# A change to a kernel

A Trainium2 kernel in Tile. Each change is traced through the code before it is run; then its result is given, and at the end why.

## The inputs

From the reference program:

~~~python
kernel_name = 'mk_xattn_seq_d1_seqx_r2_d3dc25'
_drawn_inputs = setup_inputs
def setup_inputs(seed: int=0):
    np.random.seed(seed)
    _w = jnp.asarray
    def _rec_inputs():
        import jax
        import jax.numpy as jnp
        _rk = jax.random.key(seed)
        x = -0.0003929 + 0.9999 * jax.random.normal(jax.random.fold_in(_rk, 1), (8, 512, 1024), jnp.float32)
        _lenS = 512 - jax.random.randint(jax.random.fold_in(_rk, 7), (8,), 0, max(1, 512 // 4) + 1, jnp.int32)
        _lenS2 = 512 - jax.random.randint(jax.random.fold_in(_rk, 8), (8,), 0, max(1, 512 // 4) + 1, jnp.int32)
        _ctx_2048P = jax.random.normal(jax.random.fold_in(_rk, 11), (8, 16, 1024), jnp.float32)
        _ctx_2048c = jax.random.dirichlet(jax.random.fold_in(_rk, 511), 0.3 * jnp.ones((16,), jnp.float32), (8, 512))
        _ctx_2048t = jnp.einsum('bsk,bkd->bsd', _ctx_2048c, _ctx_2048P)
        _ctx_2048t = _ctx_2048t * jax.lax.rsqrt(jnp.mean(jnp.square(_ctx_2048t)) + 1e-12) * 0.953939
        ctx_2048 = 2.81802e-05 + 1.00001 * (_ctx_2048t + 0.3 * jax.random.normal(jax.random.fold_in(_rk, 611), (8, 512, 1024), jnp.float32))
        return (x, ctx_2048)
    x, ctx_2048 = _rec_inputs()
    def _L0_xattn_setup():
        import jax, jax.numpy as jnp
        import numpy as np
        B, C1, C2, N = (8, 512, 512, 1024)
        D = C2 // 8
        key = jax.random.key(seed)
        ks = jax.random.split(key, 8)
        s1 = 1.0 / np.sqrt(C1)
        s2 = 1.0 / np.sqrt(C2)
        return {'x1': jax.random.normal(ks[0], (B, C1, N), jnp.float32), 'x2': jax.random.normal(ks[1], (B, C2, N), jnp.float32), 'Wq': jax.random.uniform(ks[2], (D, C1), jnp.float32, -s1, s1), 'bq': jax.random.uniform(ks[3], (D,), jnp.float32, -s1, s1), 'Wk': jax.random.uniform(ks[4], (D, C2), jnp.float32, -s2, s2), 'bk': jax.random.uniform(ks[5], (D,), jnp.float32, -s2, s2), 'Wv': jax.random.uniform(ks[6], (C1, C2), jnp.float32, -s2, s2), 'bv': jax.random.uniform(ks[7], (C1,), jnp.float32, -s2, s2)}
    _L0_xattn_all = _L0_xattn_setup()
    _L0_xattn_in = {k: v for k, v in _L0_xattn_all.items() if k in ('Wq', 'bq', 'Wk', 'bk', 'Wv', 'bv')}
    del _L0_xattn_all
    return {'x': x, 'ctx_2048': ctx_2048, 'L0_xattn_Wq': _L0_xattn_in['Wq'], 'L0_xattn_bq': _L0_xattn_in['bq'], 'L0_xattn_Wk': _L0_xattn_in['Wk'], 'L0_xattn_bk': _L0_xattn_in['bk'], 'L0_xattn_Wv': _L0_xattn_in['Wv'], 'L0_xattn_bv': _L0_xattn_in['bv']}
def setup_inputs(seed=0):
    import zlib
    import numpy as np
    out = dict(_drawn_inputs(seed))
    spreads = {}
    factors = {'L0_xattn_bq': 2.746, 'L0_xattn_bk': 8.0}
    for name, (base, spread) in spreads.items():
        noise = np.random.default_rng([zlib.crc32(name.encode()), seed]).standard_normal(out[name].shape)
        drawn = base * np.exp(spread * noise) if base else spread * noise
        out[name] = jnp.asarray(drawn.astype(out[name].dtype))
    for name, factor in factors.items():
        out[name] = (out[name] * factor).astype(out[name].dtype)
    return out
~~~

## The kernel

This version passes the check below. Parts that the changes do not touch are left out, as marked.

~~~python
from contextlib import ExitStack
import concourse.bass as bass
import concourse.tile as tile
from concourse import mybir
from concourse.bass import ts
from concourse.bass_isa import ReduceOp
from concourse._compat import with_exitstack
F32 = mybir.dt.float32
AF = mybir.ActivationFunctionType
ALU = mybir.AluOpType
@with_exitstack
def kernel_body(
    ctx: ExitStack,
    tc: tile.TileContext,
    x1: bass.AP,
    x2: bass.AP,
    x2T: bass.AP,
    x1h: bass.AP,
    x2h: bass.AP,
    wqk: bass.AP,
    wvT: bass.AP,
    out: bass.AP,
):
    nc = tc.nc
    P = 128
    B, C, N = x1.shape
    D = 64
    CT = C // P
    H = 512
    MH = N // P // 2
    WARM = 7
    lo, hi = slice(0, D), slice(D, 2 * D)
    const = ctx.enter_context(tc.tile_pool(name="const", bufs=1))
    sb = ctx.enter_context(tc.tile_pool(name="sb", bufs=1))
    dram = ctx.enter_context(
        tc.tile_pool(name="dram", bufs=2, space=bass.MemoryType.DRAM)
    )
    ps_s = ctx.enter_context(
        tc.tile_pool(name="ps_s", bufs=4, space=bass.MemoryType.PSUM)
    )
    ps_a = ctx.enter_context(
        tc.tile_pool(name="ps_a", bufs=1, space=bass.MemoryType.PSUM)
    )
    wqk_sb = const.tile([P, 2, wqk.shape[2]], F32, name="wqk_sb")
# ... lines 45 to 47 left out
    w = {
        k: const.tile([P, 2, C // 2], F32, name=f"w_{k}")
        for k in ("11", "12", "21", "22", "S1", "S2", "S4")
    }
    def load_values():
        for r in range(2):
            for k in range(2):
                nc.sync.dma_start(w[f"{r + 1}{k + 1}"], wvT[r, k])
    def left_sums(a, *ks):
        for k in ks:
            if k == "S3":
                nc.vector.tensor_tensor(a["21"], a["11"], a["21"], ALU.subtract)
                a["S3"] = a["21"]
            elif k == "S4":
                nc.vector.tensor_tensor(a[k], a["12"], a["S2"], ALU.subtract)
            else:
                x, y = {"S1": ("21", "22"), "S2": ("11", "S1")}[k]
                nc.vector.tensor_tensor(a[k], a[x], a[y], ALU.subtract)
    def value_sums(*ks):
        for k in ks:
            out, x, y, op = {
                "S1": ("S1", "21", "22", ALU.add),
                "S2": ("S2", "S1", "11", ALU.subtract),
                "S3": ("21", "11", "21", ALU.subtract),
                "S4": ("S4", "12", "S2", ALU.subtract),
            }[k]
            nc.vector.tensor_tensor(w[out], w[x], w[y], op)
        w["S3"] = w["21"]
    class Batch:
        def __init__(self, b):
            self.b = b
            self.a, self.e, self.t, self.y, self.o = {}, {}, {}, {}, {}
            self.mx, self.top, self.den, self.few, self.rden, self.row = {}, {}, {}, {}, {}, {}
            self.tmp, self.bank = {}, {}
            self.inner = {}
            self.six = 2 <= b < B - 2
            self.one = b >= 1
    def load_x(s, x):
        s.x = sb.tile([P, CT, N], F32, tag="x", name=f"x_{s.b}_{x.tensor.name}")
        for c in range(CT):
            nc.sync.dma_start(s.x[:, c, :], x[s.b, ts(c, P), :])
    def load_a(s, *ks):
        for k in ks:
            s.a[k] = sb.tile(
                [P, MH, C // 2], F32, tag=f"a{k}", name=f"a{k}_{s.b}", bufs=1 + (k[0] == "2")
            )
            nc.sync.dma_start(s.a[k], x2T[s.b, int(k[0]) - 1, int(k[1]) - 1])
    def sum_a(s, *ks):
        for k in ks:
            if k != "S3":
                s.a[k] = sb.tile([P, MH, C // 2], F32, tag=f"a{k}", name=f"a{k}_{s.b}")
        left_sums(s.a, *ks)
    def copied_s4(s):
        s.a["S4"] = sb.tile([P, MH, C // 2], F32, tag="aS4", name=f"aS4_{s.b}")
        nc.scalar.mul(s.a["S4"], s.a["S2"], -1.0)
    def add_s4(s):
        nc.gpsimd.dma_start(s.a["S4"], x2T[s.b, 0, 1], accum_op=ALU.add)
    def begin_s1(s):
        s.a["S1"] = sb.tile([P, MH, C // 2], F32, tag="aS1", name=f"aS1_{s.b}")
        nc.scalar.mul(s.a["S1"], s.a["22"], -1.0)
    def end_s1(s):
        nc.gpsimd.dma_start(s.a["S1"], x2T[s.b, 1, 0], accum_op=ALU.add)
    def negate(s, k):
        if k == "S2":
            s.a[k] = sb.tile([P, MH, C // 2], F32, tag="aS2", name=f"aS2_{s.b}")
        else:
            s.a[k] = s.a["21"]
        nc.scalar.mul(s.a[k], s.a["S1" if k == "S2" else "21"], -1.0)
    def add_11(s, k):
        nc.gpsimd.dma_start(s.a[k], x2T[s.b, 0, 0], accum_op=ALU.add)
    def project(s, nm, w_sb, bank=None):
        if bank:
            ps = ps_a.tile([P, H], F32, tag=bank, name=f"ps_{nm}_{s.b}")
        else:
            ps = ps_s.tile([P, H], F32, tag="s", name=f"ps_{nm}_{s.b}")
        for c in range(CT):
            for h, r in ((0, lo), (1, hi)):
                nc.tensor.matmul(
                    ps[r, :],
                    w_sb[:, c, :],
                    s.x[:, c, ts(h, H)],
                    start=(c == 0),
                    stop=(c == CT - 1),
                )
        return ps
    def queries(s, bank=None):
        ps = project(s, "q", wq_sb, bank)
        s.q = sb.tile([P, N], F32, tag="q", name=f"q_{s.b}", bufs=2)
        def evict():
            halves = ((0, lo, hi), (1, hi, lo))
            for h, r, o in halves:
                nc.scalar.activation(
                    s.q[r, ts(h, H)], ps[r, :], AF.Identity, bias=bq_sb[r, :]
                )
            for h, r, o in halves:
                nc.sync.dma_start(s.q[o, ts(h, H)], s.q[r, ts(h, H)])
        return evict
    def keys(s, bank=None):
        ps = project(s, "k", wk_sb, bank)
        s.k = sb.tile([P, H], F32, tag="k", name=f"k_{s.b}")
        nc.scalar.activation(s.k, ps, AF.Identity, bias=bk_sb)
    def scores(s, h, i, bank=None, parts=(slice(0, 512),)):
        if i == 0:
            s.e[h] = sb.tile([P, 2, MH, H], F32, tag=f"e{h}", name=f"e_{s.b}_{h}")
        e = s.e[h]
        name = f"{s.b}_{h}_{i}"
        ps = [
            ps_a.tile([P, H], F32, tag=f"{bank}{g}", name=f"ps_s{bank}{g}_{name}")
            if bank else ps_s.tile([P, H], F32, tag="s", name=f"ps_s{g}_{name}")
            for g in range(2)
        ]
        def score(n):
            for g, r in ((0, lo), (1, hi)):
                nc.tensor.matmul(
                    ps[g][:, n], s.k[r, ts(i, P)], s.q[r, ts(h, H)][:, n], start=True, stop=True
                )
        for n in parts:
            score(n)
        def copy(*halves):
            for g in halves or range(2):
                nc.scalar.copy(e[:, g, i, :], ps[g])
        copy.ps, copy.score = ps, score
        return copy
    def fold(s, h, i, kind, op):
        e = s.e[h]
        if i == 1:
            tag = "u6" if (kind, s.b, h) == ("sum", 0, 0) else "fold"
            s.mx[h] = sb.tile([P, 2, H], F32, tag=tag, name=f"{kind}_{s.b}_{h}")
        f = s.mx[h]
        nc.vector.tensor_tensor(f, e[:, :, 0, :] if i == 1 else f, e[:, :, i, :], op)
    def folds(s, h, kind, op, to=MH):
        for i in range(1, to):
            fold(s, h, i, kind, op)
            yield
    def fold_halves(s, h, op):
        f = s.mx[h]
        nc.vector.tensor_tensor(f[:, 0, :], f[:, 0, :], f[:, 1, :], op)
    def highest(s, h, halves=True):
        if halves:
            fold_halves(s, h, ALU.max)
        s.top[h] = sb.tile([P, H], F32, tag="top", name=f"top_{s.b}_{h}", bufs=2)
        nc.gpsimd.partition_all_reduce(s.top[h], s.mx[h][:, 0, :], P, ReduceOp.max)
    def total(s, h):
        fold_halves(s, h, ALU.add)
        reduce_total(s, h)
    def total_0(s):
        s.mx[0] = f = sb.tile([P, 2, H], F32, tag="fold", name=f"sum_{s.b}_0")
        x, y = (s.inner[i, "m"].rearrange("q z k (p f) -> q z k p f", p=D) for i in (1, 2))
        nc.vector.tensor_tensor(f.rearrange("q k (p z f) -> q z k p f", p=D, z=2), x, y, ALU.add)
        fold_halves(s, 0, ALU.add)
        s.den[0] = sb.tile([P, H], F32, tag="den", name=f"den_{s.b}_0", bufs=2)
        nc.gpsimd.partition_all_reduce(s.den[0], f[:, 0, :], P, ReduceOp.add)
        s.few[0] = sb.tile([D, 2, H // P], F32, tag="fews", name=f"fews_{s.b}", bufs=2)
        nc.gpsimd.dma_start(
            s.few[0].rearrange("p z f -> p (z f)"), s.den[0][0:1, :].rearrange("o (p f) -> o p f", p=D)
        )
    def sum_1(s):
        t = s.t["T3"]
        s.mx[1] = sb.tile([P, 2, H], F32, tag="fold", name=f"sum_{s.b}_1")
        nc.vector.tensor_tensor(s.mx[1], t[:, 0:2, :], t[:, 2:4, :], ALU.add)
        fold_halves(s, 1, ALU.add)
    def total_1(s):
        sum_1(s)
        reduce_total(s, 1)
    def reduce_total(s, h):
        s.den[h] = sb.tile([P, H], F32, tag="den", name=f"den_{s.b}_{h}", bufs=2)
        nc.gpsimd.partition_all_reduce(s.den[h], s.mx[h][:, 0, :], P, ReduceOp.add)
        s.few[h] = sb.tile([P, H // P], F32, tag="few", name=f"few_{s.b}_{h}", bufs=2)
        nc.gpsimd.dma_start(
            s.few[h], s.den[h][0:1, :].rearrange("o (p f) -> o p f", p=P)
        )
    def invert(s, h):
        few = s.few[h]
        s.row[h] = row = dram.tile([1, H], F32, tag="row", name=f"row_{s.b}_{h}")
        to = row.rearrange("o (p f) -> (o p) f", p=P)
        if h == 0 and s.b:
            nc.vector.tensor_tensor(few[:, 0, :], few[:, 0, :], few[:, 1, :], ALU.add)
            to = row.rearrange("o (z p f) -> (o p) z f", z=2, p=D)
        nc.vector.reciprocal(few, few)
        nc.gpsimd.dma_start(to, few)
    def spread(s, h):
        s.rden[h] = s.den[h]
        queue = nc.sync if s.b >= B - 2 else nc.gpsimd
        queue.dma_start(s.rden[h], s.row[h].broadcast_to([P, H]))
    def shares(s, h):
        invert(s, h)
        spread(s, h)
    def first_exponentials(s, g, i):
        e = s.e[0][:, g, i, :]
        nc.vector.tensor_tensor(e, e, s.top[0], ALU.subtract)
        nc.scalar.activation(e, e, AF.Exp)
    def lower(s, h, i):
        e = s.e[h][:, :, i, :]
        top = s.top[h].unsqueeze(1).to_broadcast([P, 2, H])
        nc.vector.tensor_tensor(e, e, top, ALU.subtract)
    def lowers(s, h, of, to):
        for i in range(of, to):
            lower(s, h, i)
            yield
    def exponential(s, h, i):
        e = s.e[h][:, :, i, :]
        nc.scalar.activation(e, e, AF.Exp)
    def exponentials(s, h, i):
        lower(s, h, i)
        exponential(s, h, i)
    def right_sums(t, k):
        x, y = {"T1": ("12", "11"), "T2": ("T1", "22"), "T3": ("22", "12")}[k]
        nc.vector.tensor_tensor(t[k], t[x], t[y], ALU.subtract if k == "T1" else ALU.add)
    def open_t(s):
        for n in ("T1", "T2"):
            s.t[n] = sb.tile([P, MH, H], F32, tag=f"e{n}", name=f"e{n}_{s.b}")
        e0, e1 = s.e[0], s.e[1]
        s.t |= {"11": e0[:, 0], "12": e1[:, 0], "21": e0[:, 1], "22": e1[:, 1]}
        s.t["T3"] = s.t["12"]
    def copy_t4(s, parts=(0, 2)):
        if parts[0] == 0:
            s.t["T4"] = sb.tile([P, MH, H], F32, tag="eT4", name=f"eT4_{s.b}")
        t4 = s.t["T4"]
        for i in parts:
            nc.scalar.mul(t4[:, i : i + 2, :], s.t["21"][:, i : i + 2, :], -1.0)
    def add_t4(s):
        t4 = s.t["T4"]
        for i in (0, 2):
            nc.gpsimd.dma_start(t4[:, i : i + 2, :], s.t["T2"][:, i : i + 2, :], accum_op=ALU.add)
    def sum_t3(s, i):
        t3 = s.t["T3"][:, i : i + 2, :]
        nc.gpsimd.dma_start(t3, s.t["22"][:, i : i + 2, :], accum_op=ALU.add)
    def copy_u6(s, j):
        if j == 0:
            s.tmp[6] = sb.tile([P, 2, H], F32, tag="u6", name=f"uy6_{s.b}")
        nc.scalar.copy(s.tmp[6][:, j, :], s.bank["a", j])
    def copy_u1(s, j):
        if j == 0:
            s.tmp[1] = sb.tile([P, 2, H], F32, tag="y22" if s.six else "yT1", name=f"uy1_{s.b}")
        nc.scalar.copy(s.tmp[1][:, j, :], s.bank["a", j])
    def sum_e(s, *ks):
        order = [(k, i) for i in (0, 2) for k in ks]
        for k, i in order if s.b == 0 else sorted(order):
            right_sums({n: v[:, i : i + 2, :] for n, v in s.t.items()}, k)
    def half_sums(s, part, *ks):
        for k in ks:
            right_sums({n: v[:, part, :] for n, v in s.t.items()}, k)
    def parts_6(s, k0):
        def part(j, k):
            nc.tensor.matmul(
                s.bank["a", j], s.a["S2"][:, k, ts(j, P)], s.t["T2"][:, k, :], start=False, stop=False, skip_group_check=True
            )
        if k0 == 0:
# ... lines 296 to 299 left out
        s.tmp[6] = sb.tile([P, 2, H], F32, tag="u6", name=f"uy6_{s.b}")
# ... lines 301 to 304 left out
    def keys_parts(s):
        ps = ps_s.tile([P, H], F32, tag="s", name=f"ps_k_{s.b}")
        s.k = sb.tile([P, H], F32, tag="k", name=f"k_{s.b}")
        def add(*tiles):
            for c in tiles:
                for h, r in ((0, lo), (1, hi)):
                    nc.tensor.matmul(
                        ps[r, :], wk_sb[:, c, :], s.x[:, c, ts(h, H)], start=(c == 0), stop=(c == CT - 1)
                    )
            if c == CT - 1:
                nc.scalar.activation(s.k, ps, AF.Identity, bias=bk_sb)
        return add
    def sum_y(s, k):
        y = s.y
        if k == "T2":
            for n in ("T1", "T2", "T4"):
                y[n] = sb.tile([P, 2, H], F32, tag=f"y{n}", name=f"y{n}_{s.b}")
            nc.vector.tensor_tensor(y["T2"], y["11"], y["T3"], ALU.add)
        else:
            nc.vector.tensor_tensor(y[k], y["22" if k == "T1" else "21"], y["T2"], ALU.subtract)
    def copy_yt4(s):
        nc.scalar.mul(s.y["T4"], s.y["T2"], -1.0)
    HALVES = left, right = slice(0, H // 2), slice(H // 2, H)
    MULT = {
# ... lines 329 to 336 left out
    def o_bank(s, bank):
        return {"a": "c", "c": "a"}[bank] if s.b == B - 1 else bank
    def multiply(s, stage, i, left, right, n_k, hook=None, rows=range(2)):
        ka, kb, bank, opens = MULT[i]
# ... lines 341 to 345 left out
        for j in rows:
            if opens:
                s.bank[bank, j] = ps_a.tile(
# ... lines 349 to 360 left out
            if i in (1, 6, 5):
                if j == 0:
                    s.tmp[i] = sb.tile([P, 2, H], F32, tag=f"u{i}", name=f"u{stage}{i}_{s.b}")
# ... lines 364 to 366 left out
    def multiply_o1(s):
        for j in range(2):
            s.bank["p", j] = ps = ps_s.tile([P, H], F32, tag="s", name=f"ps_o1{j}_{s.b}")
            for k in range(2):
                nc.tensor.matmul(
                    ps, w["11"][:, k, ts(j, P)], s.y["11"][:, k, :], start=k == 0, stop=False, skip_group_check=True
                )
            s.bank["a", j] = a = ps_a.tile([P, H], F32, tag=f"a{j}", name=f"ps_oa{j}_{s.b}_1")
            nc.scalar.copy(a, ps)
    LEFT = (
# ... lines 377 to 381 left out
    def weave(*streams):
        streams = list(streams)
        while streams:
            for stream in list(streams):
                if next(stream, "end") == "end":
                    streams.remove(stream)
    def singly(*operations):
        for operation in operations:
            operation()
            yield
    def in_turn(*streams):
        for stream in streams:
            yield from stream
    LEFT_SUM = (
# ... lines 396 to 400 left out
    def left_stream(s, i, x, tag):
        v = {f"{p + 1}{q + 1}": x[:, ts(q, MH // 2), ts(p, P)] for p in range(2) for q in range(2)}
        sums = sb.tile([P, 4, MH // 2, P], F32, tag=tag, name=f"aI{i}_{s.b}")
        s.inner[i] = v
        for z, (k, x, y, op) in enumerate(LEFT_SUM if i in (1, 2) else LEFT):
            v[k] = sums[:, z]
            nc.vector.tensor_tensor(v[k], v[x], v[y], op)
            yield
    def inner_left(s, i, x, tag):
        weave(left_stream(s, i, x, tag))
    def right_stream(s, i, x, *tags):
        half = x.shape[1] // 2
        v = {f"{q + 1}{r + 1}": x[:, ts(q, half), ts(r, H // 2)] for q in range(2) for r in range(2)}
        last = 4 // len(tags)
        shape = [P, last, half, H // 2]
        sums = [sb.tile(shape, F32, tag=t, name=f"eI{i}{t}_{s.b}") for t in tags]
        if i in (1, 2):
            for z, k in enumerate(("T1", "T2", "T4", "T3")):
                v[k] = sums[z // last][:, z % last]
            s.inner[i, "t"], s.inner[i, "m"] = v, sums[-1][:, last - 2 : last]
            for k, x, y, op in (
                ("T3", "22", "12", ALU.add),
                ("T2", "T3", "11", ALU.subtract),
                ("T1", "12", "11", ALU.subtract),
                ("T4", "21", "T2", ALU.subtract),
            ):
                nc.vector.tensor_tensor(v[k], v[x], v[y], op)
                yield
            return
        both, t2, t4 = sums[0][:, 0:2], sums[-1][:, last - 2], sums[-1][:, last - 1]
        part = x.rearrange("p (q k) (r n) -> p q k r n", q=2, r=2)
        nc.vector.tensor_tensor(
            both, part[:, :, :, 1, :], part[:, 0].rearrange("p k r n -> p r k n"), ALU.subtract
        )
        s.inner[i, "t"] = v | {"T1": both[:, 0], "T3": both[:, 1], "T2": t2, "T4": t4}
        yield
        nc.vector.tensor_tensor(t2, both[:, 0], v["22"], ALU.subtract)
        yield
        nc.vector.tensor_tensor(t4, v["21"], t2, ALU.add)
        yield
    def inner_right(s, i, x, *tags):
        weave(right_stream(s, i, x, *tags))
# ... lines 443 to 456 left out
    def inner_parts(s, i):
        ks = ("third", "chain") if i in ((1, 6, 7) if s.six else (2, 7)) else ("chain", "third")
        of = {k: ps_s.tile([P, H], F32, tag="s", name=f"ps_i{i}{k}_{s.b}")[:, left] for k in ks}
        return of["chain"], of["third"]
    def left_values(i, k):
        x = w[k]
        inner_w[i] = v = {f"{p + 1}{q + 1}": x[:, q : q + 1, ts(p, P)] for p in range(2) for q in range(2)}
        sums = const.tile([P, 4, 1, P], F32, name=f"w_I{k}")
        for z, (k, x, y, op) in enumerate(LEFT):
            v[k] = sums[:, z]
            nc.vector.tensor_tensor(v[k], v[x], v[y], op)
            yield
# ... lines 469 to 472 left out
    def multiply_573(s):
        s.inner["o7"], s.inner["o3"] = inner_w["o7"], inner_w["o3"]
        a = [ps_a.tile([P, H], F32, tag=f"a{j}", name=f"ps_oa{j}_{s.b}_7") for j in range(2)]
        chain, third = inner_parts(s, "o7")
        d = [ps_s.tile([P, H], F32, tag="s", name=f"ps_od{j}_{s.b}_3") for j in range(2)]
        for j in range(2):
            s.bank["a", j], s.bank["d", j] = a[j], d[j]
        v = sb.tile([P, H], F32, tag="top", name=f"vo73_{s.b}", bufs=2)
        v7, v3, copy = v[:, left], v[:, right], nc.scalar.copy
        u5 = s.tmp[5] = sb.tile([P, 2, H], F32, tag="u5", name=f"uo5_{s.b}")
        a0, a1, d0, d1 = ([x[:, left], x[:, right]] for x in (*a, *d))
# ... lines 484 to 499 left out
        def add_v(k, v):
            r, h = int(k[0]) - 1, int(k[1]) - 1
            x = s.x[:, 2 * r + 1, ts(h, H)].rearrange("p (a n) -> p a n", a=2)
            nc.vector.tensor_tensor(x, x, v.unsqueeze(1).to_broadcast([P, 2, H // 2]), ALU.add)
        for x in ORDER573:
# ... lines 505 to 519 left out
            elif x[0] == 4:
                part, k = divmod(x[1], 2)
                if x[1] == 2:
                    s.bank["last"] = last = ps_a.tile([P, H], F32, tag="c0", name="ps_last")
# ... lines 524 to 555 left out
    def multiply_all_573(s, hook):
        s.inner["o7"], s.inner["o3"] = inner_w["o7"], inner_w["o3"]
        c0, c1 = (ps_a.tile([P, H], F32, tag=f"c{j}", name=f"ps_oc{j}_{s.b}_7") for j in range(2))
        chain, third = inner_parts(s, "o7")
        d0, d1 = (ps_s.tile([P, H], F32, tag="s", name=f"ps_od{j}_{s.b}_3") for j in range(2))
        s.bank["c", 0], s.bank["c", 1], s.bank["d", 0], s.bank["d", 1] = c0, c1, d0, d1
        v = sb.tile([P, H], F32, tag="top", name=f"vo73_{s.b}", bufs=2)
        v7, v3, copy = v[:, left], v[:, right], nc.scalar.copy
        u5 = s.tmp[5] = sb.tile([P, 2, H], F32, tag="u5", name=f"uo5_{s.b}")
        steps = {
            (7, 1): (chain, True, [(c0[:, left], chain)]),
            (7, 7): (third, True, [(v7, third)]),
            (7, 6): (chain, False, [(c1[:, left], chain)]),
            (7, 2): (c0[:, left], False, []),
            (7, 5): (chain, False, [(c0[:, right], chain)]),
            (7, 4): (c1[:, left], False, [(c1[:, right], chain)]),
            (7, 3): (c0[:, right], False, []),
            (3, 7): (d1[:, left], True, []),
            (3, 1): (d1[:, right], False, [(d0[:, left], d1[:, right]), (v3, d1[:, left])]),
            (3, 6): (d1[:, right], False, [(d1[:, left], d1[:, right])]),
            (3, 2): (d0[:, left], False, []),
            (3, 5): (d1[:, right], False, [(d0[:, right], d1[:, right])]),
            (3, 4): (d1[:, left], False, []),
            (3, 3): (d0[:, right], False, []),
        }
        for i, z in ORDER_573:
            if i == 5:
                j, k = divmod(z, 2)
                ps = s.bank["a", j]
                nc.tensor.matmul(
                    ps, w["S1"][:, k, ts(j, P)], s.y["T1"][:, k, :], start=False, stop=k == 1, skip_group_check=True
                )
                if k == 1:
                    copy(u5[:, j, :], ps)
                continue
            ps, opens, copies = steps[i, z]
            inner_product(s, f"o{i}", z, ps, opens)
            for o, of in copies:
                copy(o, of)
            if (i, z) in ((7, 7), (3, 1)):
                hook(i == 3)
        def complete(b, v):
            b = b.rearrange("p (a n) -> p a n", a=2)
            nc.vector.tensor_tensor(b, b, v.unsqueeze(1).to_broadcast([P, 2, H // 2]), ALU.add)
        return lambda: complete(c1, v7), lambda: complete(d1, v3)
    def join_3(s):
        t = sb.tile([P, 2, H], F32, tag="y22", name=f"uo3_{s.b}")
        for j in range(2):
            nc.scalar.copy(t[:, j, :], s.bank["d", j])
        nc.gpsimd.dma_start(s.r12, t, accum_op=ALU.add)
    def multiply_57(s, hook):
        s.inner["o7"] = inner_w["o7"]
        on, fresh = o_bank(s, "a"), o_bank(s, "c")
        bank = [ps_a.tile([P, H], F32, tag=f"{fresh}{j}", name=f"ps_o{fresh}{j}_{s.b}_7") for j in range(2)]
        s.bank[fresh, 0], s.bank[fresh, 1] = b0, b1 = bank
        chain, third = inner_parts(s, "o7")
        if s.one:
            v = sb.tile([P, H], F32, tag="top", name=f"vo7_{s.b}", bufs=2)[:, left]
        else:
            v = sb.tile([P, 2, H], F32, tag="aI3", name=f"vo7_{s.b}")[:, 0, left]
        s.tmp[5] = sb.tile([P, 2, H], F32, tag="u5", name=f"uo5_{s.b}")
        def plain(i, j, *ks):
            ps, (ka, kb) = s.bank[on, j], (("S1", "T1"), ("S4", "22"))[i == 3]
            for k in ks:
                nc.tensor.matmul(
                    ps,
                    w[ka][:, k, ts(j, P)],
                    s.y[kb][:, k, :],
                    start=False,
                    stop=i == 3 and k == 1,
                    skip_group_check=True,
                )
            if i == 5 and 1 in ks:
                nc.scalar.copy(s.tmp[5][:, j, :], ps)
        plain(5, 0, 0, 1)
        inner_product(s, "o7", 1, chain, True, b0[:, left])
        inner_product(s, "o7", 7, third, True, v)
        hook(0)
        plain(5, 1, 0)
        inner_product(s, "o7", 6, chain, False, b1[:, left])
        hook(1)
        inner_product(s, "o7", 2, b0[:, left], False)
        plain(5, 1, 1)
        inner_product(s, "o7", 5, chain, False, b0[:, right])
        inner_product(s, "o7", 4, b1[:, left], False)
        nc.scalar.copy(b1[:, right], chain)
        plain(3, 0, 0)
        inner_product(s, "o7", 3, b0[:, right], False)
        plain(3, 0, 1)
        plain(3, 1, 0, 1)
        def complete():
            b = b1.rearrange("p (a n) -> p a n", a=2)
            nc.vector.tensor_tensor(b, b, v.unsqueeze(1).to_broadcast([P, 2, H // 2]), ALU.add)
        return complete
    def multiply_seeded(s, i, v_tag, hooks={}, bank=None):
        bank = bank or MULT[i][2]
        def fresh(j):
            s.bank[bank, j] = ps = ps_a.tile(
                [P, H], F32, tag=f"{bank}{j}", name=f"ps_y{bank}{j}_{s.b}_{i}"
            )
            return ps
        b0 = fresh(0)
        chain, third = inner_parts(s, i)
        if v_tag == "top" or s.b == B - 1 and v_tag == "r":
            v = sb.tile([P, H], F32, tag="top", name=f"v{i}_{s.b}", bufs=2)[:, left]
        else:
            v = sb.tile([P, 2, H], F32, tag=v_tag, name=f"v{i}_{s.b}")[:, 0, left]
        seeded = s.six and i == 5
        if seeded:
            nc.scalar.copy(third, s.v6)
        def step(z, ps, opens, out=None, of=None):
            inner_product(s, i, z, ps, opens)
            if out is not None:
                nc.scalar.copy(out, of)
            if z in hooks:
                hooks[z]()
        step(1, chain, True, b0[:, left], chain)
        step(7, third, not seeded, v, third)
        if s.six and i == 6:
            s.v6 = v
        b1 = fresh(1)
        step(6, chain, False, b1[:, left], chain)
        step(2, b0[:, left], False)
        step(5, chain, False, b0[:, right], chain)
        step(4, b1[:, left], False, b1[:, right], chain)
        step(3, b0[:, right], False)
        def complete(b1=b1):
            b = b1.rearrange("p (a n) -> p a n", a=2)
            nc.vector.tensor_tensor(b, b, v.unsqueeze(1).to_broadcast([P, 2, H // 2]), ALU.add)
        return complete
# ... lines 686 to 697 left out
    def multiply_41(s):
        s.inner["o1"] = inner_w["o1"]
        last = s.b == B - 1
        *inner, four0, four1 = (
            ps_s.tile([P, H], F32, tag="s", name=f"ps_i4{k}_{s.b}")
# ... lines 703 to 705 left out
        c, a = (
            [ps_a.tile([P, H], F32, tag=f"{k}{j}", name=f"ps_o{k}{j}_{s.b}_1") for j in range(2)] for k in (to, grow)
# ... lines 708 to 710 left out
        if last:
            v = sb.tile([P, H], F32, tag="top", name=f"v41_{s.b}", bufs=2)
        else:
            v = sb.tile([P, 2, H], F32, tag="r", name=f"v41_{s.b}")[:, 0]
# ... lines 715 to 746 left out
        def complete(b1, v):
            b = b1.rearrange("p (a n) -> p a n", a=2)
            nc.vector.tensor_tensor(b, b, v.unsqueeze(1).to_broadcast([P, 2, H // 2]), ALU.add)
# ... lines 750 to 770 left out
    def join_67(s):
        nc.vector.tensor_tensor(s.tmp[6], s.tmp[6], s.tmp[7], ALU.add)
    def copy_7(s, j):
        if j == 0:
            s.tmp[7] = sb.tile([P, 2, H], F32, tag="u1", name=f"uy7_{s.b}")
        nc.scalar.mul(s.tmp[7][:, j, :], s.bank["c", j], -1.0)
    def evict_t3(s):
        s.y["T3"] = y = sb.tile([P, 2, H], F32, tag="y12", name=f"yT3_{s.b}")
        for j in range(2):
            nc.vector.tensor_tensor(
                y[:, j, :], s.tmp[7][:, j, :], s.bank["c", j], ALU.subtract
            )
    def scale_y(s, *ks):
        for k in ks:
            rden = s.rden[k in ("T3", "22")].unsqueeze(1).to_broadcast([P, 2, H])
            nc.vector.tensor_tensor(s.y[k], s.y[k], rden, ALU.mult)
    RESULT = {"11": ("c", 1), "22": ("c", 5), "12": ("a", None), "21": ("c", 6)}
    def evict_y(s, k):
        bank, add = RESULT[k]
        if k == "21" and s.one:
            bank = "four"
        if k == "22":
            bank, add = "a", 6
        s.y[k] = y = sb.tile([P, 2, H], F32, tag=f"y{k}", name=f"y{k}_{s.b}")
        for j in (1, 0) if bank == "four" else range(2):
            if k == "21":
                nc.vector.tensor_tensor(y[:, j, :], s.tmp[add][:, j, :], s.bank[bank, j], ALU.subtract)
            else:
                nc.vector.tensor_tensor(y[:, j, :], s.bank[bank, j], s.tmp[add][:, j, :], ALU.add)
    def block(s, k, x):
        r, h = int(k[0]) - 1, int(k[1]) - 1
        return x[s.b, 2 * r * P : 2 * (r + 1) * P, ts(h, H)].rearrange("(t p) n -> p t n", p=P)
    def add_x1(s, k):
        nc.gpsimd.dma_start(s.tmp[RESULT[k][1]], block(s, k, x1), accum_op=ALU.add)
    def with_x1(s, k, j):
        r, h = int(k[0]) - 1, int(k[1]) - 1
        x = s.x[:, 2 * r + j, ts(h, H)]
        nc.vector.tensor_tensor(x, x, s.tmp[6 if k == "21" else 5][:, j, :], ALU.add)
    def evict_o(s, k, hook=None, rows=range(2)):
        bank, add = RESULT[k] if k != "11" else ("c" if s.one else "p", None)
        if bank != "p":
            bank = o_bank(s, bank)
        if s.b == B - 1 and k == "12":
            bank = "d"
        r, h = int(k[0]) - 1, int(k[1]) - 1
        def bias(j):
            return bv_sb[2 * r + j]
        if s.b == B - 1:
            for j in rows:
                o = s.x[:, 2 * r + j, ts(h, H)]
                nc.vector.scalar_tensor_tensor(o, s.bank[bank, j], bias(j), o, ALU.add, ALU.add)
                nc.sync.dma_start(out[s.b, ts(2 * r + j, P), ts(h, H)], o)
            return
        if add is None:
            o = sb.tile([P, 2, H], F32, tag="u1" if k == "11" else "r", name=f"r{k}_{s.b}")
            for j in range(2):
                nc.scalar.activation(o[:, j, :], s.bank[bank, j], AF.Identity, bias=bias(j))
                if hook:
                    hook(j)
            if k == "12":
                s.r12 = o
        else:
            u = s.tmp[add]
            o = sb.tile([P, 2, H], F32, tag="y12", name=f"o{k}_{s.b}") if k == "21" else u
            for j in range(2):
                nc.vector.scalar_tensor_tensor(
                    o[:, j, :], s.bank[bank, j], bias(j), u[:, j, :], ALU.add, ALU.add
                )
        def leave():
            if k != "21":
                nc.gpsimd.dma_start(o, block(s, k, x1), accum_op=ALU.add)
            nc.sync.dma_start(block(s, k, out), o)
        if hook is None and k in ("12", "22"):
            return leave
        leave()
    def last_left(s, second=False):
        o = s.x[:, 3, left]
        if second:
            nc.vector.tensor_tensor(o, o, s.bank["last"][:, left], ALU.add)
            nc.sync.dma_start(out[s.b, ts(3, P), left], o)
        else:
            nc.vector.scalar_tensor_tensor(o, s.bank["a", 1][:, left], bv_sb[3], o, ALU.add, ALU.add)
    def finish(s):
        for j, n in ((0, slice(0, H)), (1, right)):
            o = s.x[:, 2 + j, n]
            nc.vector.scalar_tensor_tensor(o, s.bank["a", j][:, n], bv_sb[2 + j], o, ALU.add, ALU.add)
            nc.sync.dma_start(out[s.b, ts(2 + j, P), n], o)
    def head_queries(s, x_sb, h, n, bank=None):
        if bank:
            ps = ps_a.tile([P, H], F32, tag=bank, name=f"ps_q_{s.b}_{h}")
        else:
            ps = ps_s.tile([P, H], F32, tag="s", name=f"ps_q_{s.b}_{h}")
        def add(*tiles):
            for c in tiles:
                for r in (lo, hi):
                    nc.tensor.matmul(
                        ps[r, n], wq_sb[:, c, :], x_sb[:, c, ts(h, H)][:, n], start=(c == 0), stop=(c == CT - 1)
                    )
            if c == CT - 1:
                nc.scalar.activation(s.q[:, ts(h, H)][:, n], ps[:, n], AF.Identity, bias=bq_sb)
        return add
    def head_keys(s, n, bank):
        ps = ps_a.tile([P, H], F32, tag=bank, name=f"ps_k{bank}_{s.b}")
        def add(*tiles):
            for c in tiles:
                for h, r in ((0, lo), (1, hi)):
                    nc.tensor.matmul(
                        ps[r, n], wk_sb[:, c, :], s.x[:, c, HALVES.index(n), h], start=(c == 0), stop=(c == CT - 1)
                    )
            if c == CT - 1:
                nc.scalar.activation(s.k[:, n], ps[:, n], AF.Identity, bias=bk_sb)
        return add
    def head(s):
        s.q = sb.tile([P, N], F32, tag="q", name=f"q_{s.b}", bufs=2)
        s.k = sb.tile([P, H], F32, tag="k", name=f"k_{s.b}")
        x1_sb = sb.tile([P, CT, N], F32, tag="x", name="x1_head")
        x2_sb = sb.tile([P, 2, MH, H], F32, tag="e1", name="x2_head")
        s.x = x2_sb.rearrange("p t c (h n) -> p c t h n", h=2)
        nc.scalar.dma_start(wqk_sb[:, 0], wqk[0])
        warm = const.tile([P, P], F32, name="warm")
        nc.vector.memset(warm, 0.0)
        ps = ps_a.tile([P, H], F32, tag="a0", name="ps_warm")
# ... lines 893 to 907 left out
        tiles = range(CT)
# ... lines 909 to 912 left out
        s.mx[0] = f = sb.tile([P, 2, H], F32, tag="fold", name=f"max_{s.b}_0")
# ... lines 914 to 922 left out
        for i, bank in ((2, "a"), (3, "c")):
            copy = scores(s, 0, i, bank)
            for g in range(2):
                nc.vector.tensor_tensor(f[:, 0, :], f[:, 0, :], copy.ps[g], ALU.max)
# ... lines 927 to 934 left out
        load_x(states[1], x1)
        copies = [scores(s, 1, 0, parts=(left,)), scores(s, 1, 1, "c", parts=(left,))]
        for copy in copies:
            copy.score(right)
        copies.append(scores(s, 1, 2))
        copies.pop(0)()
        copies.append(scores(s, 1, 3))
        for g in range(2):
            for i in range(MH):
# ... lines 944 to 949 left out
    def head_second(s, n):
        fold(s, 1, 2, "max", ALU.max)
        value_sums("S1", "S2")
        fold(s, 1, 3, "max", ALU.max)
        evict = queries(n)
        load_x(n, x2)
        evict()
        highest(s, 1)
        sum_a(s, "S2")
        value_sums("S3")
        for i in range(MH - 1):
            exponentials(s, 1, i)
    def scores_and(n, h, i_bank, bank, project):
        for i in range(MH):
            if n.b == B - 1 and h == 0 and i == 3:
                scores(n, h, i, "a")()
            else:
                scores(n, h, i, bank if i == i_bank else None)()
        return project()
    def nothing():
        pass
    def period(s, n, nn, nnn):
        late = s.b >= 1
        five = late and n is not None
        def first(i, rows=range(2)):
            multiply(s, "y", i, s.a, s.t, MH, rows=rows)
        def second(i):
            if i == 1:
                multiply_o1(s)
            else:
                multiply(s, "o", i, w, s.y, 2)
        def next_queries():
            evict = queries(nn, "c0")
            load_x(nn, x2)
            if late:
                return evict
            evict()
        def next_keys():
            keys(nn)
            if nnn:
                load_x(nnn, x1)
        def scores_0():
            then = scores_and(n, 0, 1, "c", next_queries if nn else nothing)
            if s.six:
                copy_u6(s, 0)
                copy_u6(s, 1)
                nc.gpsimd.dma_start(s.tmp[6], s.tmp[1], accum_op=ALU.add)
                add_t4(s)
                weave(folds(n, 0, "max", ALU.max), right_stream(s, 7, s.t["T3"], "yT1", "yT2"))
                highest(n, 0)
            elif s.b:
                sums_7 = right_stream(s, 7, s.t["T3"], "yT1", "yT2")
                if nn is None:
                    next(sums_7)
                weave(sums_7, folds(n, 0, "max", ALU.max))
                highest(n, 0)
            return then
        def while_11(j):
            if five and j == 0 and nn:
                exponential(n, 0, 3)
        def while_57(j):
            if nn:
                exponential(n, 1, j)
            elif j == 0:
                exponential(n, 0, 3)
            else:
                exponential(n, 1, 0)
        def early_s2():
            negate(n, "S2")
            add_11(n, "S2")
        if not s.t:
            open_t(s)
        if s.b == 0:
# ... lines 1023 to 1040 left out
            more_keys(0, 1, 2, 3)
            load_x(nn, x1)
            parts_6(s, 0)
            parts_6(s, 2)
            sum_e(s, "T3")
            weave(right_stream(s, 5, s.t["T1"], "y21", "u5"))
            total_1(s)
            add_t4(s)
            load_a(n, "21", "22")
            scores_0()
            shares(s, 0)
            weave(left_stream(s, 7, s.a["S3"], "yT4"), right_stream(s, 7, s.t["T3"], "yT1", "yT2"))
            complete_5 = multiply_seeded(s, 5, "r")
            value_sums("S4")
# ... lines 1055 to 1063 left out
            shares(s, 1)
            complete_3 = multiply_seeded(s, 3, "r", {7: lambda: copy_7(s, 1)}, "c")
            join_67(s)
            evict_y(s, "22")
            weave(left_values("o7", "21"))
            lower(n, 0, 0)
            lower(n, 0, 1)
            complete_3()
            evict_t3(s)
            weave(left_stream(s, 4, s.a["22"], "a12"), right_stream(s, 4, s.t["T4"], "eT2"))
            scale_y(s, "11", "T3", "22")
        else:
            complete_1 = multiply_seeded(s, 1, "y11", {4: lambda: copied_s4(s)} if s.b > 1 else {2: lambda: exponential(s, 1, 3)})
            early = s.b > 1 and n is not None
            complete_1()
            sum_e(s, *(("T2",) if early else ("T1", "T2")))
            sums_5 = (
                left_stream(s, 5, s.a["S1"], "i2"),
                right_stream(s, 5, s.t["T1"], "aI3" if s.six else "y21", "u1"),
            )
            if not early:
                sum_t3(s, 0)
                if n:
                    sum_t3(s, 2)
                else:
                    t3 = s.t["T3"][:, 2:4, :]
                    nc.vector.tensor_tensor(t3, t3, s.t["22"][:, 2:4, :], ALU.add)
            if n:
                for leave in s.leave:
                    leave()
            if n and not early:
                invert(s, 0)
            if s.b > 1:
                add_s4(s)
            if s.six:
                weave(left_stream(s, 6, s.a["S2"], "i2"), right_stream(s, 6, s.t["T2"], "yT2", "y21"))
            else:
                if s.b == 1:
                    weave(sums_5[0], left_values("o1", "11"))
                if n and nn is None:
                    next(sums_5[1])
                    weave(sums_5[0])
# ... lines 1106 to 1110 left out
            complete_2 = multiply_seeded(
                s, 2, "yT1" if s.six else "y22", {5: lambda: copy_u1(s, 0), 4: lambda: copy_u1(s, 1)}
            )
            if n is None:
# ... lines 1115 to 1199 left out
        if n:
# ... lines 1201 to 1206 left out
            else:
                scores(n, 1, 0)()
                scores(n, 1, 1)()
                third = scores(n, 1, 2, "a")
                third(0)
                scores(n, 1, 3)()
                third(1)
            if s.b == 0:
                exponential(n, 0, 0)
            if nn:
                if s.b:
                    begin_s1(n)
                    end_s1(n)
                next_keys()
        if five and nn is None:
            scale_y(s, "T3")
            fold(n, 1, 1, "max", ALU.max)
            sum_y(s, "T2")
            fold(n, 1, 2, "max", ALU.max)
        elif five:
            scale_y(s, "11")
            weave(
                right_stream(s, "o1", s.y["11"], "i2"),
                in_turn(singly(lambda: scale_y(s, "T3")), folds(n, 1, "max", ALU.max, 2)),
            )
            sum_y(s, "T2")
            fold(n, 1, 2, "max", ALU.max)
            scale_y(s, "22")
        else:
            if late:
                scale_y(s, "T3", "22")
            sum_y(s, "T2")
            if s.b == 0:
                sum_y(s, "T1")
        hooks = {}
        if s.b == 0:
            hooks = {6: lambda: exponential(n, 0, 1)}
        if five:
            fold(n, 1, 3, "max", ALU.max)
            if s.six:
                sums_o3 = right_stream(s, "o3", s.y["22"], "aI3")
                next(sums_o3)
            products = multiply_41(s)
            next(products)
            highest(n, 1)
            sums_o7 = right_stream(s, "o7", s.y["T3"], "eT1")
            next(sums_o7)
            next(products, None)
            if nn:
                copy_yt4(s)
            if s.six:
                exponential(n, 0, 2)
            if nn is None:
                begin_s1(n)
                end_s1(n)
# ... lines 1262 to 1267 left out
        if n:
            load_a(n, "12")
        if nn:
            load_a(nn, "21", "22")
        evict_y(s, "21")
        scale_y(s, "21")
        if five and nn:
            nc.gpsimd.dma_start(s.y["T4"], s.y["21"], accum_op=ALU.add)
        if n is None:
            sum_y(s, "T1")
        if five:
            if nn is None:
                scale_y(s, "22")
            sum_y(s, "T1")
            weave(
                in_turn(
                    lowers(n, 0, 2 + s.six, MH),
                    left_values("o3", "S4") if s.b == 1 else (),
                    lowers(n, 1, 0, 2),
                ),
                in_turn(sums_o7, sums_o3 if s.six else ()),
            )
        if s.b == 0:
            sum_y(s, "T4")
        if n is None:
            sum_y(s, "T4")
            inner_right(s, "o7", s.y["T3"], "eT1")
        if s.b == 0:
            second(1)
        if s.b == 0:
            exponentials(n, 0, 2)
            lower(n, 0, 3)
            inner_right(s, "o7", s.y["T3"], "eT1")
            weave(folds(n, 1, "max", ALU.max))
            highest(n, 1)
            inner_left(n, 1, n.a["11"], "i2")
        second(6)
        if s.b == 0:
            exponential(n, 0, 3)
        if five and not s.six:
            exponential(n, 0, 2)
        if s.b == 0:
# ... lines 1310 to 1312 left out
        else:
            nc.gpsimd.dma_start(s.x[:, 2:4, 0:H], s.tmp[6], accum_op=ALU.add)
        second(2)
        evict_o(s, "11", while_11 if n else None)
        if s.b == 0:
            add_x1(s, "21")
        if n:
            if five:
                sums_1 = left_stream(n, 1, n.a["11"], "i2")
                next(sums_1)
                weave(
                    sums_1,
                    singly(lambda: lower(n, 1, 2), *([] if nn else [lambda: sum_y(s, "T4")]), lambda: lower(n, 1, 3)),
                )
        if n is None:
            inner_right(s, "o3", s.y["22"], "eT2")
            multiply_573(s)
        elif late:
            if s.six:
                complete_7, complete_3 = multiply_all_573(s, while_57)
            else:
                complete_7 = multiply_57(s, while_57)
            if five:
                if nn is None:
                    exponential(n, 1, 1)
                exponential(n, 1, 2)
                exponential(n, 1, 3)
                early_s2()
        else:
            complete_7 = multiply_57(s, lambda j: early_s2() if j else None)
            add_11(n, "S3")
            exponentials(n, 1, 0)
        if n is None:
            pass
        elif late:
            if s.six:
                sums_n1 = right_stream(n, 1, n.e[0][:, 0], "yT2", "yT1")
                next(sums_n1)
            complete_7()
        else:
            complete_7()
        if n:
            leave = evict_o(s, "22")
            if s.six:
                complete_3()
        if five:
            open_t(n)
            if nn:
                sum_e(n, "T1")
                sum_t3(n, 0)
                sum_t3(n, 2)
        if five:
            leave()
        if s.b == 0:
            exponentials(n, 1, 1)
            exponentials(n, 1, 2)
        if n:
            weave(
                in_turn(
                    sums_n1 if s.six else right_stream(n, 1, n.e[0][:, 0], "yT1", "yT2"),
                    singly(*([lambda: lower(n, 1, 3)] if s.b == 0 else [])),
                    right_stream(n, 2, n.e[0][:, 1], "eT4"),
                ),
                left_stream(n, 2, n.a["12"], "aI3" if n.b > 1 else "aS4"),
            )
            last = evict_o(s, "12")
            if s.six:
                join_3(s)
            if five:
                negate(n, "S3")
                add_11(n, "S3")
            n.leave = [last] if five else [leave, last]
            second(4)
            total_0(n)
# ... lines 1387 to 1395 left out
_OUT = (8, 512, 1024)
def kernel(x, ctx_2048, L0_xattn_Wq, L0_xattn_bq, L0_xattn_Wk, L0_xattn_bk, L0_xattn_Wv, L0_xattn_bv):
# ... lines 1398 to 1417 left out
    for name, a in laid.items():
        a = _np.ascontiguousarray(a)
        arrays[f"in_{name}_dram"] = a
        args.append(nc.dram_tensor(f"in_{name}_dram", a.shape, mybir.dt.from_np(a.dtype), kind="ExternalInput").ap())
    args.append(nc.dram_tensor("out_0_dram", _OUT, F32, kind="ExternalOutput").ap())
# ... lines 1423 to 1427 left out
~~~

## The check

Each version is built for the chip and then run in the instruction-level simulator with its race detector on. The run must end, and the outputs must be finite and agree with the reference within bounds. A version can fail by a data race, a semaphore race, a deadlock, NaN or inf, wrong values, a read of memory that it has not written, or a refusal by the build. The simulator fills memory that was never written with NaN and refuses most reads of bytes that still belong to an earlier tile. Tile gives a tile its slot at its first write; tiles of one tag take their slots in the order in which the code first writes them, while other ready work may be reordered; a deadlock over slots is found when the kernel is built. The race detector takes semaphore waits and drains, with what follows from them, as order. Queue order serves between TensorE's matmuls and transposes, except in the row-tile case below; on another engine it does not order a compute instruction's write after an earlier compute instruction's read, whatever the distance. It also counts as data races, when nothing orders them, two engines on one PSUM bank and 32-partition quadrant, reads included; two matmuls from different row tiles of one tiling mode into one bank and quadrant; and two Pool instructions in which different Q7 cores both read or both write the same 16 partitions, the cores being counted from each operand's start partition. A wait on an engine's compute instruction covers its earlier compute instructions. Most reads of SBUF or PSUM bytes last written under another tensor's name are refused, padding included.

## Change 1, to the kernel above

~~~diff
--- before.py
+++ after.py
@@ -80,7 +80,9 @@
             self.mx, self.top, self.den, self.few, self.rden, self.row = {}, {}, {}, {}, {}, {}
             self.tmp, self.bank = {}, {}
             self.inner = {}
-            self.six = 2 <= b < B - 2
+            self.six = 2 <= b < B - 1
+            self.three = 2 <= b < B - 2
+            self.lent = b == B - 2
             self.one = b >= 1
     def load_x(s, x):
         s.x = sb.tile([P, CT, N], F32, tag="x", name=f"x_{s.b}_{x.tensor.name}")
@@ -251,8 +253,13 @@
         lower(s, h, i)
         exponential(s, h, i)
     def right_sums(t, k):
-        x, y = {"T1": ("12", "11"), "T2": ("T1", "22"), "T3": ("22", "12")}[k]
-        nc.vector.tensor_tensor(t[k], t[x], t[y], ALU.subtract if k == "T1" else ALU.add)
+        x, y, op = {
+            "T1": ("12", "11", ALU.subtract),
+            "T2": ("T1", "22", ALU.add),
+            "T3": ("22", "12", ALU.add),
+            "T2 of T3": ("T3", "11", ALU.subtract),
+        }[k]
+        nc.vector.tensor_tensor(t[k[:2]], t[x], t[y], op)
     def open_t(s):
         for n in ("T1", "T2"):
             s.t[n] = sb.tile([P, MH, H], F32, tag=f"e{n}", name=f"e{n}_{s.b}")
@@ -269,6 +276,14 @@
         t4 = s.t["T4"]
         for i in (0, 2):
             nc.gpsimd.dma_start(t4[:, i : i + 2, :], s.t["T2"][:, i : i + 2, :], accum_op=ALU.add)
+    def begin_t1(s):
+        for i in (0, 2):
+            nc.scalar.mul(s.t["T1"][:, i : i + 2, :], s.t["22"][:, i : i + 2, :], -1.0)
+    def end_t1(s):
+        for i in (0, 2):
+            nc.gpsimd.dma_start(
+                s.t["T1"][:, i : i + 2, :], s.t["T2"][:, i : i + 2, :], accum_op=ALU.add
+            )
     def sum_t3(s, i):
         t3 = s.t["T3"][:, i : i + 2, :]
         nc.gpsimd.dma_start(t3, s.t["22"][:, i : i + 2, :], accum_op=ALU.add)
@@ -961,10 +976,7 @@
             exponentials(s, 1, i)
     def scores_and(n, h, i_bank, bank, project):
         for i in range(MH):
-            if n.b == B - 1 and h == 0 and i == 3:
-                scores(n, h, i, "a")()
-            else:
-                scores(n, h, i, bank if i == i_bank else None)()
+            scores(n, h, i, bank if i == i_bank else None)()
         return project()
     def nothing():
         pass
@@ -1076,7 +1088,9 @@
             complete_1 = multiply_seeded(s, 1, "y11", {4: lambda: copied_s4(s)} if s.b > 1 else {2: lambda: exponential(s, 1, 3)})
             early = s.b > 1 and n is not None
             complete_1()
-            sum_e(s, *(("T2",) if early else ("T1", "T2")))
+            sum_e(s, *(("T2 of T3",) if s.lent else ("T2",) if early else ("T1", "T2")))
+            if s.lent:
+                end_t1(s)
             sums_5 = (
                 left_stream(s, 5, s.a["S1"], "i2"),
                 right_stream(s, 5, s.t["T1"], "aI3" if s.six else "y21", "u1"),
@@ -1243,7 +1257,7 @@
             hooks = {6: lambda: exponential(n, 0, 1)}
         if five:
             fold(n, 1, 3, "max", ALU.max)
-            if s.six:
+            if s.three:
                 sums_o3 = right_stream(s, "o3", s.y["22"], "aI3")
                 next(sums_o3)
             products = multiply_41(s)
@@ -1252,8 +1266,7 @@
             sums_o7 = right_stream(s, "o7", s.y["T3"], "eT1")
             next(sums_o7)
             next(products, None)
-            if nn:
-                copy_yt4(s)
+            copy_yt4(s)
             if s.six:
                 exponential(n, 0, 2)
             if nn is None:
@@ -1271,7 +1284,7 @@
             load_a(nn, "21", "22")
         evict_y(s, "21")
         scale_y(s, "21")
-        if five and nn:
+        if five:
             nc.gpsimd.dma_start(s.y["T4"], s.y["21"], accum_op=ALU.add)
         if n is None:
             sum_y(s, "T1")
@@ -1285,7 +1298,7 @@
                     left_values("o3", "S4") if s.b == 1 else (),
                     lowers(n, 1, 0, 2),
                 ),
-                in_turn(sums_o7, sums_o3 if s.six else ()),
+                in_turn(sums_o7, sums_o3 if s.three else ()),
             )
         if s.b == 0:
             sum_y(s, "T4")
@@ -1322,13 +1335,13 @@
                 next(sums_1)
                 weave(
                     sums_1,
-                    singly(lambda: lower(n, 1, 2), *([] if nn else [lambda: sum_y(s, "T4")]), lambda: lower(n, 1, 3)),
+                    singly(lambda: lower(n, 1, 2), lambda: lower(n, 1, 3)),
                 )
         if n is None:
             inner_right(s, "o3", s.y["22"], "eT2")
             multiply_573(s)
         elif late:
-            if s.six:
+            if s.three:
                 complete_7, complete_3 = multiply_all_573(s, while_57)
             else:
                 complete_7 = multiply_57(s, while_57)
@@ -1353,14 +1366,17 @@
             complete_7()
         if n:
             leave = evict_o(s, "22")
-            if s.six:
+            if s.three:
                 complete_3()
         if five:
             open_t(n)
             if nn:
-                sum_e(n, "T1")
+                if not n.lent:
+                    sum_e(n, "T1")
                 sum_t3(n, 0)
                 sum_t3(n, 2)
+                if n.lent:
+                    begin_t1(n)
         if five:
             leave()
         if s.b == 0:
@@ -1376,7 +1392,7 @@
                 left_stream(n, 2, n.a["12"], "aI3" if n.b > 1 else "aS4"),
             )
             last = evict_o(s, "12")
-            if s.six:
+            if s.three:
                 join_3(s)
             if five:
                 negate(n, "S3")
~~~

### Trace

**Step 1. Hunks in order.**
- `Batch`: B=8. `six` was b=2..5 and is now b=2..6. `three` is 2..5, `lent` is b=6 only.
- `right_sums`: an operator table, plus key "T2 of T3" writing `t["T2"]`.
- `begin_t1`/`end_t1`: ScalarE writes T1 (tag eT1) from "22"; Pool-queue DMAs then accumulate T2 into it.
- `scores_and`: the bank "a" case for batch 7, h=0, i=3 is gone; that score uses ps_s.
- Start of period 6: T2 comes from T3, then `end_t1`.
- `sums_o3`, `multiply_all_573`, `complete_3` and `join_3` move to `three`.
- `copy_yt4` and the DMA into `y["T4"]` now run at b=6; the VectorE `sum_y(s, "T4")` in the weave goes.
- End of period 5 (n=6): no `sum_e(n, "T1")`; `begin_t1(n)` follows `sum_t3`.
- Remaining printed uses of `s.six` now also cover b=6, among them tags, `scores_0`, product 6, seeding, `exponential(n, 0, 2)`, `sums_n1`.

**Step 2. Values of T1 and T2 for batch 6.** The ordinary values are T1 = E12−E11 and T2 = T1+E22 = E12−E11+E22. In period 5, `sum_t3(n, 0)` and `sum_t3(n, 2)` make the "12" view E12+E22, and `open_t` has set `s.t["T3"] = s.t["12"]`. `begin_t1` writes −E22. In period 6, "T2 of T3" gives T3−11 = E12+E22−E11. `end_t1` gives −E22+T2 = E12−E11. Both agree. Is `t[k[:2]]` right for every key? "T1", "T2" and "T3" keep two letters, and "T2 of T3" gives "T2". `sum_e` sorts (k,i) pairs with one k, so i=0,2, and its slices cover both halves. `half_sums` passes old keys, which keep their operators.

**Step 3. Who writes those bytes first?** `begin_t1` reads e1[:,1] of batch 6, k=0..3. In period 5, `while_57(False)` and `while_57(True)` run `exponential(n, 1, 0)` and `(n, 1, 1)`, since False and True count as 0 and 1; then `exponential(n, 1, 2)` and `(n, 1, 3)` follow, all before `open_t(n)`. T1 is therefore wholly written before its accumulation: two slices of 2 tiles cover MH=4. T2 is wholly written by `sum_e` before `end_t1` reads it. ScalarE to DMA, VectorE to DMA and DMA to VectorE are tile accesses, ordered by generated semaphores. The accumulate's exclusive access concerns only T1, and its next reader, `right_stream(s, 5, s.t["T1"], ...)`, comes later in code.

**Step 4. Slot eT1.** Earlier holder: `right_stream(s, "o7", s.y["T3"], "eT1")` for s=5, read by `multiply_all_573`, which is written before `begin_t1(n)`. The next printed holder is o7 of period 6, first written after product 5's right sums have consumed T1. There is no circular claim in the printed lines. T2 keeps its first write at the opening of period 6, as in batches 2..5.

**Step 5. Tags of period 6 under `six`.** `left_stream(n, 2, n.a["12"], "aI3")` was written in period 5 and is read by product 2. `right_stream(s, 5, ..., "aI3", "u1")` wants the same slot. Could it be started before product 2? The printed `next(sums_5[1])` for `nn is None` lies in the `else` of `if s.six`, so batch 6 no longer reaches it. Where sums_5 is consumed afterwards is among the omitted lines. Likewise "i2" goes to product 6's left sums before product 2, and sums_5[0] is a generator whose tile is allocated only when stepped. `copy_u1` now takes y22, whose previous holder is `join_3` of batch 5, ended by its DMA. Product 2's v takes yT1, the slot the tmp[1] copy used to have at b=6. The two do not collide, since tmp[1] moved to y22 through the same flag.

**Step 6. Product 6 before 5.** `seeded = s.six and i == 5` needs `s.v6`; `multiply_seeded` sets it when `s.six and i == 6`. The sums for 6 are printed under `if s.six`. The calls for 6 and 5 are partly omitted and cannot be settled here.

**Step 7. PSUM in `scores_0`.** For n=7, i=0 takes two ps_s banks, i=1 takes c0/c1, i=2 two ps_s banks, i=3 two more. Tag "s" has four buffers, so i=3 waits for i=0's copies, which are already issued: `scores(...)()` copies at once. Bank "a" must now survive until `copy_u6`, which reads `s.bank["a", j]` after `scores_and`. Removing the "a" claim at i=3 is precisely what prevents a tile of tag a0/a1 from being wanted before U6 is read. `nothing` returns None for batch 6, as earlier.

**Step 8. y T4.** `sum_y(s, "T2")` creates the T1, T2 and T4 tiles in the `five and nn is None` branch, before `copy_yt4`. It writes −T2 over [P,2,H]; after `scale_y(s, "21")` the DMA adds y21, giving 21−T2, the same as the removed `sum_y`. The first reader, `second(4)`, is far later. Batch 7 has `five` false and keeps its own `sum_y(s, "T4")`. No batch adds it twice.

**Step 9. Exponentials of batch 7 in period 6.** `exponential(n, 0, 2)` now runs early and `lowers(n, 0, 2 + s.six, MH)` starts at 3. Who lowers tile 2? No printed line does for `six`, for any batch; it must lie in the omitted lines. Batches 2..5 need the same omitted lowering, but whether its condition is `six` or `nn` is unseen. Tile 3 is lowered in the weave, then exponentiated in `while_57(0)` since nn is None; `(n, 1, 0)` follows at j=1, and 1, 2, 3 afterwards. The later `exponential(n, 0, 2)` is guarded by `not s.six`, so there is no double exponential.

**Step 10. Output products of batch 6.** `multiply_57` stays, needing no `sums_o3`. Its `plain(3, ...)` accumulates S4×22 into bank "a", and `evict_o(s, "12")` reads it without `join_3`. `complete_3` is defined only under `three`, and every printed call is now under `three`. y22 is scaled in the `nn is None` branch before `sum_y(s, "T1")`.

**Step 11. `sums_n1` for n=7.** It takes "yT2","yT1" before `complete_7`. Its first write, T3, goes to yT1, last held by y T1, which `plain(5, ...)` has read. yT2's holder, y T2, was read by `second(6)`. Its inputs e0[:,0] are all exponentiated by `while_57(0)`. `total_0` reads `inner[1, "m"]`, taken from `sums[-1]`, so the swapped tags still hold T4 and T3. Batch 7's `multiply_seeded(s, 1, ...)` reads by key.

**Step 12. Space and operands.** No new tag or larger shape is printed. ScalarE reads and writes SBUF in fp32; accumulating DMAs leave from gpsimd, as the Trainium skill's DMA page requires for accumulation.

**Step 13. Weighing.** No printed line yields a fault. The riskiest new access is `end_t1` accumulating onto T1, closed by `begin_t1` covering both halves and `sum_e` preceding it. The remaining doubt is omitted code keyed on `nn` rather than `six` in period 6, such as the lowering of tile 2 (wrong values) or the place of sums_5 (deadlock). The forecast is a pass, with that reservation.

Verdict before the run: it passes the check (chance of passing: 71 in 100).

### Result

The version passed the check.

## Why change 1 passed

A near version deadlocked:

~~~text
DeadlockException: Deadlock detected!
Tile ps_sa0_7_0_3_3693 (needed by I-3695, InstMatmult from kernel.py::163) is waiting for a slot of tag 'a0' of pool 'ps_a' (bufs=1); all of that tag's slots are held by ps_ya0_6_6_3631.
If the tiles on a line above must be live at the same time, raise bufs= for their tag or give some of them another tag.
  line 1442, in kernel: with _tile.TileContext(nc) as tc:
~~~

From that version to this one:

~~~diff
--- before.py
+++ after.py
@@ -977,8 +977,5 @@
     def scores_and(n, h, i_bank, bank, project):
         for i in range(MH):
-            if n.b == B - 1 and h == 0 and i == 3:
-                scores(n, h, i, "a")()
-            else:
-                scores(n, h, i, bank if i == i_bank else None)()
+            scores(n, h, i, bank if i == i_bank else None)()
         return project()
     def nothing():
~~~

The delicate place is `scores_0` in period 6, where `s.six` is now true for batch 6. Product 6 sits in bank "a" until `copy_u6(s, 0)` and `copy_u6(s, 1)` read `s.bank["a", j]`, and those stand after `scores_and(n, 0, 1, "c", ...)`. Pool `ps_a` has `bufs=1`, so any a0 tile that batch 7's scores write in between needs the slot whose remaining reader comes later in the code.

The near version keeps `scores(n, h, i, "a")()` for `n.b == B - 1 and h == 0 and i == 3`. Its message names that pair: `ps_sa0_7_0_3_3693` waits for tag 'a0', held by `ps_ya0_6_6_3631`, product 6 of batch 6. That `copy_u6` is the missing release is likely; the message names only the holder.

The version that passed sends that score to `ps_s`, tag "s", four buffers, each score copied out at once by `scores(...)()`. In the kernel before the change the "a" case was harmless at b=6: `six` was false there, so the branch with `copy_u6` was not taken in `scores_0`.

The deciding rule, one slot per tag released only after its last access, comes from `bufs=1` in the code and from the message; it deadlocked the near version because `tc.manual_schedule()` in the kernel keeps each engine in written order, with that score's copies ahead of `copy_u6` on ScalarE.

On a chip. No chip run of this version is shown, and a pass in the simulator leaves that open.

The trace in hindsight. Step 7 decided it: it names the removed "a" claim and the `copy_u6` read after `scores_and`. Step 13 ranks another access, `end_t1`, as the riskiest, though step 7's was the one shown to break. Step 10 is false in one clause: `complete_3` is not defined and called only under `three`, since the `s.b == 0` branch also sets it from `multiply_seeded(s, 3, ...)` and calls it; its conclusion for batch 6 is unaffected. Steps 5, 6 and 9 rested on left-out lines: where sums_5 is consumed, the calls of products 6 and 5, and who lowers tile 2 of batch 7. The pass settles, for the simulator, the doubts of step 13 about wrong values from that lowering and a deadlock from sums_5.

To carry over. When a per-batch flag is widened so that a PSUM tile of a one-buffer tag is read out later, check every tile of that tag written between its last matmul and the moved read-out, including special cases for the following batch.
